# A change to a kernel

A Trainium2 kernel in raw Bass. Each change is traced through the code before it is run; then its result is given, and at the end why.

## The inputs

From the reference program:

~~~python
kernel_name = 'mk_conv_seq_d4_conv_nchw16_r4_045031'
~~~

The reference program's inputs, by name, type and shape:

~~~text
x: float32 [16, 16, 32, 32]
L0_conv_pn_g: float32 [1024]
L0_conv_pn_b: float32 [1024]
L0_conv_Wqk_p: float32 [1024, 2048]
L0_conv_Wv_p: float32 [1024, 1024]
L0_conv_conv_p_w: float32 [128, 1, 3, 3]
L0_conv_conv_p_b: float32 [128]
L0_conv_Wout_p: float32 [1024, 1024]
L0_conv_pln_g: float32 [1024]
L0_conv_pln_b: float32 [1024]
L0_conv_Wqk_w: float32 [1024, 2048]
L0_conv_wn_g: float32 [16384]
L0_conv_wn_b: float32 [16384]
L0_conv_Wv_w: float32 [16384, 1024]
L0_conv_conv_w_w: float32 [128, 1, 3, 3]
L0_conv_conv_w_b: float32 [128]
L0_conv_Wout_w: float32 [1024, 16384]
L1_conv_w1: float32 [16, 16, 3, 3]
L1_conv_b1: float32 [16]
L1_conv_w2: float32 [16, 16, 3, 3]
L1_conv_b2: float32 [16]
L2_conv_w1: float32 [16, 16, 3, 3]
L2_conv_b1: float32 [16]
L2_conv_w2: float32 [16, 16, 3, 3]
L2_conv_b2: float32 [16]
L3_conv_alpha_param: float32 []
L3_conv_beta_param: float32 []
~~~

## The kernel

This version passes the check below. Parts that the changes do not touch are left out, as marked.

~~~python
from contextlib import ExitStack
import concourse.bass as bass
from concourse import mybir
F32 = mybir.dt.float32
FR = mybir.dt.float32r
ALU = mybir.AluOpType
ACT = mybir.ActivationFunctionType
AX = mybir.AxisListType
P = 128
B, C, S = 16, 16, 32
HEADS = 8
PS = 8
PPW = S // PS
TOK = B * PPW * PPW
PD = PS * PS * C
WD = S * S * C
DH = PD // HEADS
KC = PD // P
TT = TOK // P
NBLK = TT * HEADS
BL = B // TT
G = 4
RG = S // G
WP = S + 2
ROWF = WP * B
ROW = S * B
NSLOT = 4
SLOTF = KC * 1024
PREFIX = ["q", "V0", "V1", "k", "V2", "V3", "V4", "v", "V5", "V6", "V7", "o", "wq", "wk"]
NV = WD // P // KC
NO = WD // 1024
V_FIRST = 8
STEPS = 10
NCH = 4
SLOTS = STEPS * NCH
LOOP_FROM = NCH + 3
LOOPS = (SLOTS + 1 - LOOP_FROM) // NCH
LOOP_END = LOOP_FROM + NCH * LOOPS
LN_EPS, D_EPS, DT = 1e-5, 1e-6, 0.01
NCONV = 4
PARAMS = [("pn_g", KC), ("pn_b", KC), ("pln_g", KC), ("pln_b", KC), ("wn_g", P), ("wn_b", P),
          ("cp_w", 9), ("cp_b", 1), ("cw_w", KC), ("cw_b", KC), ("conv_b", NCONV), ("alpha", 1), ("beta", 1),
          ("ident", P), ("mask", P), ("pool", P)]
COL, _at = {}, 0
for _n, _w in PARAMS:
    COL[_n] = (_at, _at + _w)
    _at += _w
NPARAM = _at
UX = ((1, "SV"), (-1, "-SV"))
UY = ((0, "2DV"), (1, "DV"), (-1, "DV"))
UXY = ((2, "DS"), (1, "2DS"), (-1, "-2DS"), (-2, "-DS"))
UYY = ((0, "6DD"), (1, "4DD"), (-1, "4DD"), (2, "DD"), (-2, "DD"))
UXX = ((0, "-2SS"), (2, "SS"), (-2, "SS"))
MATS = ["SV", "-SV", "DV", "2DV", "SS", "-2SS", "DS", "2DS", "-2DS", "-DS", "DD", "4DD", "6DD", "-2DD"]
PW = S + 4
PROW = PW * B
NVM = 2 * len(MATS) * P
def build(nc, x_patch, x_window, x_conv, params, wqk_p, wv_p, wout_p, wqk_w, wv_w, wout_w,
          conv_band, conv_halo, vmats, edge, y_rows, out):
    with ExitStack() as ctx:
        def sb(name, cols):
            return ctx.enter_context(nc.sbuf_tensor(name, [P, cols], F32))
        def sem(name):
            return ctx.enter_context(nc.semaphore(name))
        with ExitStack() as shared:
            vmr = shared.enter_context(nc.sbuf_tensor("vmr", [P, NVM], FR))
            u_parts = shared.enter_context(nc.sbuf_tensor("u_parts", [P, 2 * NCH * PROW], FR))
# ... lines 68 to 72 left out
        reg_a = sb("reg_a", 2048)
        reg_b = sb("reg_b", 2048)
# ... lines 75 to 78 left out
        reg_g = sb("reg_g", 2048)
        small = sb("small", 896)
        bank = ctx.enter_context(nc.psum_tensor("bank", [P, 8, 512], F32))
        def par(name):
            a, b = COL[name]
            return prm[:, a:b]
# ... lines 85 to 98 left out
        xa4 = xa[:, :].rearrange("p (g w b) -> p g w b", g=G, b=B)
        xb4 = reg_d[:, :].rearrange("p (g w b) -> p g w b", g=G, b=B)
        at = [0]
        def sm(cols):
            at[0] += cols
            return small[:, at[0] - cols:at[0]]
# ... lines 105 to 110 left out
        logit, lmax, wexp, wwt, omd, fct, line, ds, nds = (sm(2) for _ in range(9))
# ... lines 112 to 114 left out
        wft = sm(KC * 2 * B)
        ld_patch, ld_prm, ld_win, ld_img = sem("ld_patch"), sem("ld_prm"), sem("ld_win"), sem("ld_img")
        ld_slot = [sem(f"ld_slot{r}") for r in range(NSLOT)]
        ld_band, ld_vm = sem("ld_band"), sem("ld_vm")
# ... lines 119 to 121 left out
        ve = {n: sem("ve_" + n) for n in (
            "order", "consts", "patch_part", "patch_centred", "fl", "win_sums", "win_centred", "win_sq_sums", "xw", "pl_sums",
            "pl_sq_sums", "pln", "negmax", "prob", "pf", "dsl", "stage", "conv", "bank_turn", "img",
            "clip1", "clip2", "slope", "outer", "cross", "kh", "cliph", "diff", "clipd", "u", "pad", "fin", "u0")}
        ac = {n: sem("ac_" + n) for n in (
            "order", "patch_sq", "patch_std", "fl", "win_sq", "win_std", "pl_std", "qkv", "vt", "exp", "pt", "rows",
            "wwk", "wv", "conv", "evac1", "sqr", "lnw", "psq", "w15", "lnd", "inv", "beta", "x3", "hi", "vm")}
        po = {n: sem("po_" + n) for n in ("zero", "stat", "bandz", "padz", "lo", "cxy", "m", "absum", "hn", "nk")}
        halo_x, halo_y = sem("halo_x"), sem("halo_y")
        st_rows, ld_u, st_out = sem("st_rows"), [sem(f"ld_u{x}") for x in range(NCH)], sem("st_out")
        block = ctx.enter_context(nc.Block())
        stat = reg_e
        STATF = KC * B + B
        stat_v = [reg_e[:, 1024 + m * STATF:1024 + (m + 1) * STATF] for m in range(4)]
        CB = (RG + 2) * C
        bands = reg_c[:, 0:3 * NCONV * CB].rearrange("p (m n) -> p m n", n=CB)
        hmats = xw[:, 0:NCONV * P].rearrange("p (m n) -> p m n", n=P)
        halo_of = {0: reg_e[:, :].rearrange("p (g n) -> p g n", g=G), 1: reg_f[:, :].rearrange("p (g n) -> p g n", g=G)}
        la = [NVM + 2 * NCH * PROW]
        def arena(cols):
            la[0] += cols
            return ring[:, la[0] - cols:la[0]]
        u = arena(NCH * PROW).rearrange("p (x w b) -> p x w b", x=NCH, b=B)
        x3 = reg_a[:, :].rearrange("p (x n) -> p x n", x=NCH)
        edge_m = arena(P)
        dual = lambda cols: [arena(cols) for _ in range(2)]
        u_hi = [u_parts[:, c * PROW:(c + 1) * PROW] for c in range(NCH)]
        u_lo = [u_parts[:, (NCH + c) * PROW:(NCH + c + 1) * PROW] for c in range(NCH)]
        u_in = lambda c: u[:, c, 2:S + 2, :]
        vm = ring[:, la[0]:la[0] + NVM]
        fld = dual(5 * ROW)
        sqs = dual(3 * ROW)
        cxy, mxy, slope = dual(ROW), dual(ROW), dual(ROW)
        ab, abs_ = dual(2 * ROW), dual(ROW)
        num = dual(2 * ROW)
# ... lines 157 to 161 left out
        def result(x):
            return kh[x // 2][:, (x % 2) * ROW:(x % 2 + 1) * ROW]
        def mat(name, first):
            n = MATS.index(name) + (0 if first else len(MATS))
            return vmr[:, n * P:(n + 1) * P]
        def slot_ready(eng, k):
            eng.wait_ge(ld_slot[k % NSLOT], 16 * (k // NSLOT + 1))
        k0 = len(PREFIX)
        k1 = k0 + NV - V_FIRST
        U_PREFIX = V_FIRST + 2
        U_V = U_PREFIX + NV - V_FIRST
        U_ALL = U_V + NO
# ... lines 174 to 183 left out
        def _(sp):
# ... lines 185 to 187 left out
            for k, kind in enumerate(PREFIX + ["V"] * NSLOT):
                if k >= NSLOT:
                    sp.wait_ge(*released[k - NSLOT])
                if kind in ("q", "k"):
                    n0 = 0 if kind == "q" else PD
# ... lines 193 to 199 left out
                else:
                    src = wv_w[vslot].rearrange("p (k n) -> p k n", k=KC)
                    vslot += 1
                sp.dma_start(slot[k % NSLOT], src).then_inc(ld_slot[k % NSLOT], 16)
            with sp.Fori(1, (NV - V_FIRST) // NSLOT) as i:
                for m in range(NSLOT):
                    sp.wait_ge(pe["slot_used"], i * NSLOT + (U_PREFIX + m - NSLOT + 1))
                    r = (k0 + m) % NSLOT
                    sp.dma_start(ring[:, r * SLOTF:(r + 1) * SLOTF], wv_w[i * NSLOT + (V_FIRST + m)]).then_inc(ld_slot[r], 16)
            with sp.Fori(0, NO // NSLOT) as i:
                for m in range(NSLOT):
                    sp.wait_ge(pe["slot_used"], i * NSLOT + (U_V + m - NSLOT + 1))
                    r = (k1 + m) % NSLOT
                    sp.dma_start(ring[:, r * SLOTF:(r + 1) * SLOTF], wout_w[i * NSLOT + m]).then_inc(ld_slot[r], 16)
            sp.wait_ge(pe["slot_used"], U_ALL)
            sp.dma_start(vm, vmats).then_inc(ld_vm, 16)
            sp.dma_start(edge_m, edge).then_inc(ld_vm, 16)
            for layer in range(NCONV):
                src, halo, hs = (xa4, halo_of[0], halo_x) if layer % 2 == 0 else (xb4, halo_of[1], halo_y)
                if layer == 0:
                    sp.wait_ge(ve["stage"], NO)
                    sp.wait_ge(po["zero"], 4)
                elif layer % 2 == 0:
                    sp.wait_ge(ve["conv"], G * layer // 2)
                else:
                    sp.wait_ge(ac["conv"], G * (layer + 1) // 2)
                for dw in range(3):
                    sp.dma_start(halo[dw * C:(dw + 1) * C, 1:G, :],
                                 src[P - C:P, 0:G - 1, dw:dw + S, :].rearrange("p g w b -> p g (w b)")).then_inc(hs, 16)
                    sp.dma_start(halo[(3 + dw) * C:(4 + dw) * C, 0:G - 1, :],
                                 src[0:C, 1:G, dw:dw + S, :].rearrange("p g w b -> p g (w b)")).then_inc(hs, 16)
            for g in range(G):
                sp.wait_ge(ve["conv"], G * NCONV // 2 - G + g + 1)
                sp.dma_start(y_rows[:, g * RG:(g + 1) * RG, :].rearrange("c r n -> r c n"),
                             xa4[:, g, 1:S + 1, :].rearrange("p w b -> p (w b)")).then_inc(st_rows, 16)
            sp.wait_ge(st_rows, 16 * G)
            sp.wait_ge(po["padz"], 1)
            for x in range(NCH):
                sp.dma_start(u_in(x).rearrange("p w b -> p (w b)"),
                             y_rows[x * 4:(x + 1) * 4].rearrange("c h n -> (c h) n")).then_inc(ld_u[x], 16)
            for x in range(NCH):
                sp.wait_ge(ve["fin"], x + 1)
                sp.dma_start(out[x * P:(x + 1) * P, :], result(x)).then_inc(st_out, 16)
            sp.wait_ge(st_out, 16 * NCH)
        @block.tensor
        def _(te):
            def used(ins):
                ins.then_inc(pe["slot_used"], 1)
            def all_sum(dst, src, ready, value, signal):
                te.wait_ge(ready, value)
                te.matmul(dst, ones[:, :], src, start=True, stop=True).then_inc(pe[signal], 1)
            def project_t(k, first):
                slot_ready(te, k)
# ... lines 253 to 264 left out
            def thin(k, lhs, b_, n0, start, stop):
                for c in range(KC):
                    for j in range(4):
                        ins = te.matmul(bank[32 * j:32 * j + 32, b_, n0:n0 + 256], lhs(c),
                                        slot[k % NSLOT][:, c, 256 * j:256 * j + 256],
                                        start=start and c == 0, stop=stop and c == KC - 1, skip_group_check=True)
                return ins
            def v_slot(s):
                k = PREFIX.index(f"V{s}")
                slot_ready(te, k)
                used(thin(k, lambda c: xw[:, (s * KC + c) * B:(s * KC + c) * B + 2 * B], 7, 0, s == 0, False))
# ... lines 276 to 354 left out
            te.matmul(bank[:, 3, 0:64], reg_b[:, 0:P], ident.rearrange("p (g b) -> p g b", g=G)[:, :, 0:B],
                      start=True, stop=True).then_inc(pe["ds"], 1)
            with te.Fori(0, (NV - V_FIRST) // NSLOT) as i:
                for m in range(NSLOT):
                    te.wait_ge(ld_slot[(k0 + m) % NSLOT], i * 16 + 16 * ((k0 + m) // NSLOT + 1))
                    te.wait_ge(po["stat"], i * NSLOT + (m + 1))
                    used(thin(k0 + m, lambda c: stat_v[m][:, c * B:(c + 2) * B], 7, 0, False, False))
            with te.Fori(0, NO // NSLOT) as i:
                for m in range(NSLOT):
                    te.wait_ge(ld_slot[(k1 + m) % NSLOT], i * 16 + 16 * ((k1 + m) // NSLOT + 1))
                    te.wait_ge(ve["bank_turn"], i * NSLOT + (m + 1))
                    used(thin(k1 + m, lambda c: wft[:, c * 2 * B:(c + 1) * 2 * B], 4 + m, 0, True, True))
            te.wait_ge(ve["stage"], NO)
            te.wait_ge(ld_band, 16 * (RG + 2))
            for layer in range(NCONV):
                src, halo, hs = (xa4, halo_of[0], halo_x) if layer % 2 == 0 else (xb4, halo_of[1], halo_y)
                b0 = 4 * (layer % 2)
                for g in range(G):
                    if layer:
                        te.wait_ge(ve["conv"] if layer % 2 == 0 else ac["conv"],
                                   G * layer // 2 - G + g + 1 if layer % 2 == 0 else G * (layer // 2) + g + 1)
                    for dw in range(3):
                        te.matmul(bank[:, b0 + g, :], bands[:, layer * 3 + dw, C:C + P],
                                  src[:, g, dw:dw + S, :], start=(dw == 0), stop=False)
                te.wait_ge(hs, 96 * (layer // 2 + 1))
                for g in range(G):
                    te.matmul(bank[:, b0 + g, :], hmats[0:6 * C, layer, :], halo[0:6 * C, g, :],
                              start=False, stop=True).then_inc(pe["conv"], 1)
            def stencil(dst, c, first, terms, ends):
                last = None
                for part in (u_hi[c], u_lo[c]):
                    p3 = part.rearrange("p (w b) -> p w b", b=B)
                    for n, (off, m) in enumerate(terms):
                        last = te.matmul(dst, mat(m, first), p3[:, 2 + off:2 + off + S, :],
                                         start=(part is u_hi[c] and n == 0),
                                         stop=(part is u_lo[c] and n == len(terms) - 1 and not ends))
                    if ends:
                        last = te.matmul(dst.rearrange("p (w b) -> p w b", b=B)[:, 0:S:S - 1, :], mat(ends, first),
                                         p3[:, 2:S + 2:S - 1, :], start=False, stop=part is u_lo[c])
                return last
            def fields(k, c, first, wait):
                b1 = 5 * (c % 2)
                te.wait_ge(po["lo"], k + 1)
                if wait:
                    te.wait_ge(ac["evac1"], k - 1)
                stencil(bank[:, b1, :], c, first, UX, None)
                stencil(bank[:, b1 + 1, :], c, first, UY, None)
                stencil(bank[:, b1 + 2, :], c, first, UXY, None).then_inc(pe["fld1"], 1)
                if wait or c:
                    te.wait_ge(ve["clip2"], k)
                stencil(bank[:, 3, :], c, first, UYY, "-2DD")
                stencil(bank[:, 4, :], c, first, UXX, None).then_inc(pe["fld2"], 1)
            te.wait_ge(ac["vm"], 1)
            te.wait_ge(ld_vm, 32)
            te.wait_ge(ve["conv"], G * NCONV // 2)
            for k in range(4):
                fields(k, k, True, k >= 2)
            with te.Fori(1, STEPS) as i:
                for c in range(NCH):
                    fields(i * NCH + c, c, False, True)
            te.wait_ge(ve["clip2"], SLOTS)
            for x in range(NCH):
                te.wait_ge(ve["pad"], SLOTS - NCH + x + 1)
                te.matmul(bank[:, x, :], edge_m, u_in(x), start=True, stop=True).then_inc(pe["edge"], 1)
        @block.vector
        def _(v):
            n_order = [0]
            def then(ins):
                n_order[0] += 1
                ins.then_inc(ve["order"], 1)
                v.wait_ge(ve["order"], n_order[0])
            def kb(row, k):
                return row.unsqueeze(1).to_broadcast([P, k, row.shape[1]])
# ... lines 428 to 556 left out
            v.wait_ge(ld_img, 16)
            v.wait_ge(po["zero"], 1)
            for t in range(TT):
                tr = reg_b[:, 1024 * (1 - t):1024 * (2 - t)].rearrange("p (w n) -> p w n", n=32)
                then(v.transpose(tr, rows[:, t, :].rearrange("p (r w c) -> p w r c", r=2, w=S)))
                then(v.tensor_tensor(tr, tr, kb(dst[:, t * 32:(t + 1) * 32], S), ALU.mult))
                xv = xa4[:, :, 1:S + 1, t * BL:(t + 1) * BL].rearrange("p g w b -> p w g b")
                v.tensor_tensor(xv, xv, tr.rearrange("p w (g b) -> p w g b", b=BL), ALU.add).then_inc(ve["img"], 1)
            v.wait_ge(ac["wv"], 1)
            wv_s, w0, t1, t2 = (reg_b[:, 256 * n:256 * n + 256] for n in range(4))
# ... lines 567 to 570 left out
            r3 = lambda a: a.rearrange("p (k b) -> p k b", b=2 * B)
            cb = lambda n: par(n).unsqueeze(2).to_broadcast([P, KC, 2 * B])
            then(v.tensor_tensor(r3(t1), r3(t1), cb("cw_w"), ALU.mult))
            then(v.tensor_tensor(r3(t1), r3(t1), cb("cw_b"), ALU.add))
            v.wait_ge(ve["img"], TT)
            v.tensor_tensor(wft, t1, t2, ALU.add).then_inc(ve["bank_turn"], NSLOT)
            with v.Fori(0, NO // NSLOT) as i:
                for m in range(NSLOT):
                    v.wait_ge(pe["slot_used"], i * NSLOT + (U_V + m + 1))
                    tr = reg_b[:, 1024 + 256 * m:1024 + 256 * (m + 1)]
                    v.transpose(tr, bank[:, 4 + m, 0:256]).then_inc(ve["bank_turn"], 1)
                    v.wait_ge(ve["bank_turn"], i * NSLOT + (NSLOT + m + 1))
                    xv = xa4[:, bass.ds(i, 1), 1 + 8 * m:9 + 8 * m, :].rearrange("p g w b -> p (g w) b")
                    v.tensor_tensor(xv, xv, tr.rearrange("p (w b) -> p w b", b=2 * B)[:, :, 0:B],
                                    ALU.add).then_inc(ve["stage"], 1)
            for n in range(G * NCONV // 2):
                layer, g = 1 + 2 * (n // G), n % G
                v.wait_ge(pe["conv"], layer * G + g + 1)
                if n == 0:
                    v.wait_ge(ve["stage"], NO)
                    v.wait_ge(halo_x, 96)
                if n == G:
                    v.wait_ge(ve["conv"], G)
                    v.wait_ge(halo_x, 192)
                v.scalar_tensor_tensor(xa4[:, g, 1:S + 1, :], bank[:, 4 + g, :].rearrange("p (w b) -> p w b", b=B),
                                       par("conv_b")[:, layer:layer + 1], xa4[:, g, 1:S + 1, :],
                                       ALU.add, ALU.add).then_inc(ve["conv"], 1)
            def f(par_, n, m=1):
                return fld[par_][:, n * ROW:(n + m) * ROW]
            def both_ends(c, col, step, apart):
                at = u[:, c, col:col + 1, :]
                return bass.AP(at.tensor, at.offset, [at.ap[0], [apart * B, 2], [step * B, 2], [1, B]])
            def slot_step(k, q, c, new, old, end, first=False):
                n = 1 - q
                if new:
                    v.wait_ge(ac["evac1"], k)
                    v.tensor_scalar(f(n, 0, 3), f(n, 0, 3), 10.0, -10.0, ALU.min, ALU.max).then_inc(ve["clip1"], 1)
                if end:
                    v.wait_ge(ac["beta"], k - 2)
                    v.scalar_tensor_tensor(dif[n], kh[n][:, 0:ROW], par("alpha"), hb[n],
                                           ALU.mult, ALU.add).then_inc(ve["diff"], 1)
                if new:
                    v.wait_ge(pe["fld2"], k)
                    v.tensor_scalar(f(n, 3, 2), bank[:, 3:5, :].rearrange("p x n -> p (x n)"), 10.0, -10.0,
                                    ALU.min, ALU.max).then_inc(ve["clip2"], 1)
                if end:
                    v.wait_ge(ve["diff"], k - 2)
                    v.tensor_scalar(dif[n], dif[n], 1.0, -1.0, ALU.min, ALU.max).then_inc(ve["clipd"], 1)
                if new:
                    v.wait_ge(ac["sqr"], k)
                    v.scalar_tensor_tensor(slope[n], sqs[n][:, 0:ROW], 1.0, sqs[n][:, ROW:2 * ROW],
                                           ALU.add, ALU.add).then_inc(ve["slope"], 1)
                if end:
                    v.wait_ge(ve["clipd"], k - 2)
                    if first:
                        v.wait_ge(ac["x3"], k - 2)
                    v.scalar_tensor_tensor(u_in(c), dif[n].rearrange("p (w b) -> p w b", b=B), DT, u_in(c),
                                           ALU.mult, ALU.add).then_inc(ve["u"], 1)
                if old:
                    v.wait_ge(po["nk"], k - 1)
                    v.wait_ge(po["hn"], k - 1)
                    v.wait_ge(ac["inv"], k - 1)
                    v.tensor_tensor(kh[q], num[q], inv[q], ALU.mult).then_inc(ve["kh"], 1)
                if end:
                    v.wait_ge(ve["u"], k - 2)
                    v.tensor_copy(both_ends(c, 0, 2, PW - 3), both_ends(c, 3, 0, S - 3)).then_inc(ve["pad"], 1)
                if new:
                    v.wait_ge(ve["clip2"], k)
                    v.scalar_tensor_tensor(ab[n], sqs[n][:, 0:2 * ROW], 1.0, f(n, 3, 2),
                                           ALU.add, ALU.mult).then_inc(ve["outer"], 1)
                if old:
                    v.wait_ge(ve["kh"], k - 1)
                    v.tensor_scalar(kh[q], kh[q], 5.0, -5.0, ALU.min, ALU.max).then_inc(ve["cliph"], 1)
                if new:
                    v.wait_ge(po["cxy"], k)
                    v.scalar_tensor_tensor(cxy[n], cxy[n], -2.0, f(n, 2), ALU.mult, ALU.mult).then_inc(ve["cross"], 1)
            for n in ("alpha", "beta"):
                then(v.scalar_tensor_tensor(par(n), par(n), -1.0, par(n), ALU.mult, ALU.max))
            for x in range(NCH):
                v.wait_ge(ld_u[x], 16)
                v.tensor_copy(u[:, x, 0:PW:PW - 1, :], u[:, x, 2:S + 2:S - 1, :]).then_inc(ve["u0"], 1)
            for k in range(1, LOOP_FROM):
                slot_step(k, k % 2, (k - 3) % NCH, True, k > 1, k > 2, True)
            with v.Fori(1, LOOPS + 1) as i:
                for m in range(NCH):
                    slot_step(i * NCH + (m + 3), (m + 3) % 2, m, True, True, True)
            for k in range(LOOP_END, SLOTS + 3):
                slot_step(k, k % 2, (k - 3) % NCH, k <= SLOTS, k <= SLOTS + 1, True)
            for x in range(NCH):
                v.wait_ge(pe["edge"], x + 1)
                v.wait_ge(ac["x3"], x + 1)
                if x == 0:
                    v.wait_ge(ve["diff"], SLOTS)
                v.scalar_tensor_tensor(result(x), bank[:, x, :], 0.7, x3[:, x, :], ALU.mult, ALU.add).then_inc(ve["fin"], 1)
        @block.scalar
        def _(a):
# ... lines 667 to 669 left out
            a.wait_ge(ve["patch_centred"], 1)
            a.activation(reg_b[:, :], reg_a[:, :], ACT.Square).then_inc(ac["patch_sq"], 1)
            a.wait_ge(pe["patch_var"], 1)
            a.activation(rstd_p, bank[:, 1, 0:TOK], ACT.Sqrt, bias=eps_ln, scale=1.0 / PD).then_inc(ac["patch_std"], 1)
            a.wait_ge(ld_prm, 16)
            for c in range(KC):
# ... lines 676 to 691 left out
            for n in range(4):
                a.wait_ge(pe["qkv"], 8 + n + 1)
                a.activation(reg_e[:, n * 512:(n + 1) * 512], bank[:, 4 + n % 2, :], ACT.Copy).then_inc(ac["qkv"], 1)
            for n in range(4):
                a.wait_ge(pe["vt"], n + 1)
                a.activation(reg_f[:, n * 512:(n + 1) * 512], bank[:, 4 + n % 2, :], ACT.Copy).then_inc(ac["vt"], 1)
            a.wait_ge(ve["negmax"], 1)
            for i in range(NBLK):
                a.activation(prob[:, i, :], prob[:, i, :], ACT.Exp, bias=negmax[:, i:i + 1],
                             accum_out=psum_exp[:, i:i + 1]).then_inc(ac["exp"], 1)
            for n in range(4):
                a.wait_ge(pe["pt"], n + 1)
                a.activation(reg_b[:, n * 512:(n + 1) * 512], bank[:, 4 + n % 2, :], ACT.Copy).then_inc(ac["pt"], 1)
            for n in range(4):
                a.wait_ge(pe["out"], n + 1)
                a.activation(reg_c[:, n * 512:(n + 1) * 512], bank[:, 4 + n % 2, :], ACT.Copy).then_inc(ac["rows"], 1)
            a.wait_ge(pe["slot_used"], U_PREFIX)
            a.activation(reg_b[:, 0:256], bank[:, 6, 256:512], ACT.Copy).then_inc(ac["wwk"], 1)
            a.wait_ge(ve["dsl"], 1)
            a.activation(wexp, logit, ACT.Exp).then_inc(ac["wwk"], 1)
            a.wait_ge(pe["slot_used"], U_V)
            a.wait_ge(ve["img"], TT)
            a.activation(reg_b[:, 0:256], bank[:, 7, 0:256], ACT.Copy).then_inc(ac["wv"], 1)
            for n in range(G * NCONV // 2):
                layer, g = 2 * (n // G), n % G
                a.wait_ge(pe["conv"], layer * G + g + 1)
                if n == 0:
                    a.wait_ge(po["zero"], 2)
                if n == G:
                    a.wait_ge(halo_y, 96)
                a.activation(xb4[:, g, 1:S + 1, :], bank[:, g, :].rearrange("p (w b) -> p w b", b=B), ACT.Relu,
                             bias=par("conv_b")[:, layer:layer + 1]).then_inc(ac["conv"], 1)
            def high(k, c, later):
                if not later:
                    a.wait_ge(ve["u0"], c + 1)
                else:
                    a.wait_ge(ve["pad"], k - (NCH - 1))
                    a.wait_ge(pe["fld2"], k - (NCH - 1))
                a.activation(u_hi[c], u[:, c].rearrange("p w b -> p (w b)"), ACT.Copy).then_inc(ac["hi"], 1)
            def evac1(k, n):
                a.wait_ge(pe["fld1"], k)
                a.activation(fld[n][:, 0:3 * ROW], bank[:, 5 * n:5 * n + 3, :].rearrange("p x n -> p (x n)"),
                             ACT.Copy).then_inc(ac["evac1"], 1)
            def slot_step(k, q, new, old, c, ahead):
                n = 1 - q
                if old:
                    a.wait_ge(ac["psq"], k - 1)
                    a.wait_ge(ac["w15"], k - 1)
                    a.activation(den[q], den[q], ACT.Ln, bias=d_eps).then_inc(ac["lnd"], 1)
                if new:
                    a.wait_ge(ve["clip1"], k)
                    a.activation(sqs[n], fld[n][:, 0:3 * ROW], ACT.Square).then_inc(ac["sqr"], 1)
                if old:
                    a.wait_ge(ac["lnd"], k - 1)
                    a.activation(inv[q], den[q], ACT.Exp, scale=-1.0).then_inc(ac["inv"], 1)
                if new:
                    a.wait_ge(ve["slope"], k)
                    a.activation(lnw[n], slope[n], ACT.Ln, bias=d_eps).then_inc(ac["lnw"], 1)
                    a.activation(den[n][:, 0:ROW], slope[n], ACT.Square).then_inc(ac["psq"], 1)
                    a.wait_ge(ac["lnw"], k)
                    a.activation(den[n][:, ROW:2 * ROW], lnw[n], ACT.Exp, bias=ln2, scale=1.5).then_inc(ac["w15"], 1)
                if c is not None:
                    high(k + 1, c, k + 1 >= NCH)
                if ahead:
                    evac1(k + 1, q)
                if old:
                    a.wait_ge(ve["cliph"], k - 1)
                    a.activation(hb[q], kh[q][:, ROW:2 * ROW], ACT.Copy, scale=par("beta")).then_inc(ac["beta"], 1)
            nc.scalar.preload_act_table_set("natural_log_exp_and_others")
            a.wait_ge(ld_vm, 32)
            a.activation(vmr[:, :], vm, ACT.Copy).then_inc(ac["vm"], 1)
            high(0, 0, False)
            high(1, 1, False)
            for x in range(NCH):
                a.wait_ge(ld_u[x], 16)
                a.activation(x3[:, x, :], u_in(x).rearrange("p w b -> p (w b)"), ACT.Copy, scale=0.3).then_inc(ac["x3"], 1)
            evac1(1, 0)
            for k in range(1, LOOP_FROM):
                slot_step(k, k % 2, True, k > 1, (k + 1) % NCH, True)
            with a.Fori(1, LOOPS + 1) as i:
                for m in range(NCH):
# ... lines 773 to 776 left out
        def _(p):
            p.memset(xa[:, :], 0.0).then_inc(po["zero"], 1)
            p.wait_ge(pe["scores"], 4)
            p.memset(reg_d[:, :], 0.0).then_inc(po["zero"], 1)
            p.wait_ge(pe["attn"], 4)
            p.wait_ge(ve["xw"], 1)
            for m in range(NSLOT):
                n = V_FIRST + m
                p.tensor_copy(stat_v[m], xw[:, n * KC * B:n * KC * B + STATF]).then_inc(po["stat"], 1)
            with p.Fori(1, (NV - V_FIRST) // NSLOT) as i:
                for m in range(NSLOT):
                    p.wait_ge(pe["slot_used"], i * NSLOT + (U_PREFIX + m - NSLOT + 1))
                    p.tensor_copy(stat_v[m], xw[:, bass.ds(i * (NSLOT * KC * B) + (V_FIRST + m) * KC * B, STATF)])\
                        .then_inc(po["stat"], 1)
            p.wait_ge(ve["img"], TT)
            p.memset(bands, 0.0).then_inc(po["bandz"], 1)
            p.wait_ge(po["bandz"], 1)
            for r in range(RG):
                p.dma_start(bands[r * C:(r + 1) * C, :, r * C:(r + 3) * C],
                            conv_band.rearrange("c (m n) -> c m n", n=3 * C)).then_inc(ld_band, 16)
            p.wait_ge(pe["slot_used"], U_V)
            p.memset(hmats, 0.0).then_inc(po["bandz"], 1)
            p.wait_ge(po["bandz"], 2)
            halo_src = conv_halo.rearrange("c (s m n) -> c s m n", s=2, n=C)
            p.dma_start(hmats[0:3 * C, :, 0:C], halo_src[:, 0]).then_inc(ld_band, 16)
            p.dma_start(hmats[3 * C:6 * C, :, P - C:P], halo_src[:, 1]).then_inc(ld_band, 16)
            p.memset(reg_e[:, :], 0.0).then_inc(po["zero"], 1)
            p.wait_ge(ve["pf"], 4)
            p.memset(reg_f[:, :], 0.0).then_inc(po["zero"], 1)
            p.wait_ge(pe["slot_used"], U_ALL)
            p.memset(u, 0.0).then_inc(po["padz"], 1)
            def low(k, c):
                p.wait_ge(ac["hi"], k + 1)
                p.tensor_tensor(u_lo[c], u[:, c].rearrange("p w b -> p (w b)"),
                                u_hi[c].bitcast(F32), ALU.subtract).then_inc(po["lo"], 1)
            def slot_step(k, q, c):
                p.wait_ge(ve["clip1"], k)
                p.tensor_tensor(cxy[q], fld[q][:, 0:ROW], fld[q][:, ROW:2 * ROW], ALU.mult).then_inc(po["cxy"], 1)
                p.wait_ge(ve["clip2"], k)
                p.tensor_tensor(mxy[q], fld[q][:, 3 * ROW:4 * ROW], fld[q][:, 4 * ROW:5 * ROW], ALU.mult).then_inc(po["m"], 1)
                p.wait_ge(po["m"], k)
                p.wait_ge(ac["sqr"], k)
                p.tensor_tensor(num[q][:, 0:ROW], mxy[q], sqs[q][:, 2 * ROW:3 * ROW], ALU.subtract).then_inc(po["nk"], 1)
                p.wait_ge(ve["outer"], k)
                p.tensor_tensor(abs_[q], ab[q][:, 0:ROW], ab[q][:, ROW:2 * ROW], ALU.add).then_inc(po["absum"], 1)
                if c is not None:
                    low(k + 1, c)
                p.wait_ge(ve["cross"], k)
                p.wait_ge(po["absum"], k)
                p.tensor_tensor(num[q][:, ROW:2 * ROW], abs_[q], cxy[q], ALU.add).then_inc(po["hn"], 1)
            low(0, 0)
            low(1, 1)
# ... lines 829 to 836 left out
def vertical_operators(np):
    sv = np.eye(S) * 2 + np.eye(S, k=1) + np.eye(S, k=-1)
    dv = np.eye(S, k=1) - np.eye(S, k=-1)
    edge = np.eye(S)
    edge[0], edge[S - 1] = edge[1], edge[S - 2]
    ops = {"SV": sv / 8, "DV": dv / 8, "SS": sv @ sv / 64, "DS": dv @ sv / 64, "DD": dv @ dv / 64}
    def op(name):
        factor = name[:-2]
        return {"": 1, "-": -1}.get(factor) or int(factor), ops[name[-2:]]
    four = lambda m: np.kron(np.eye(P // S), m.T)
    mats = [four(op(n)[0] * op(n)[1]) for n in MATS] + [four(op(n)[0] * op(n)[1] @ edge) for n in MATS]
    return (np.concatenate(mats, 1).astype(np.float32), four(edge).astype(np.float32))
def kernel(**inputs):
# ... lines 850 to 857 left out
    d["x_window"] = x.transpose(2, 3, 1, 0).reshape(P, P * B)
    d["x_conv"] = x.reshape(B, C, G, RG, S).transpose(3, 1, 2, 4, 0).reshape(P, G * ROW)
    L0 = {k[len("L0_conv_"):]: v for k, v in a.items() if k.startswith("L0_conv_")}
    d["wqk_p"], d["wv_p"], d["wout_p"] = L0["Wqk_p"], L0["Wv_p"], L0["Wout_p"]
    d["wqk_w"] = L0["Wqk_w"].reshape(32, 4, KC, 2, PD).transpose(3, 1, 0, 2, 4).reshape(2, P, SLOTF)
    d["wv_w"] = L0["Wv_w"].reshape(P, NV, SLOTF).transpose(1, 0, 2)
    d["wout_w"] = L0["Wout_w"].reshape(4, KC, 32, G, 4, 2, 4, 8, C).transpose(3, 6, 0, 2, 1, 4, 7, 5, 8)\
        .reshape(NO, P, SLOTF)
    by_quadrant = lambda t: np.broadcast_to(t.reshape(1, 4, 32).transpose(0, 2, 1)[:, :, None, :], (4, 32, 2, 4)).reshape(P, KC)
    conv_w = np.stack([a[f"L{l}_conv_w{i}"] for l in (1, 2) for i in (1, 2)])
    conv_b = np.stack([a[f"L{l}_conv_b{i}"] for l in (1, 2) for i in (1, 2)])
    d["conv_band"] = conv_w[:, :, :, ::-1, :].transpose(2, 0, 4, 3, 1).reshape(C, 3 * NCONV * 3 * C)
    d["conv_halo"] = conv_w[:, :, :, 0::2, :].transpose(4, 2, 3, 0, 1).reshape(3 * C, 2 * NCONV * C)
# ... lines 871 to 873 left out
    cols = {
# ... lines 875 to 880 left out
        "conv_b": np.tile(conv_b.T, (RG, 1)),
# ... lines 882 to 891 left out
    for n in ("x_patch", "x_window", "x_conv", "params", "wqk_p", "wv_p", "wout_p", "wqk_w", "wv_w", "wout_w",
# ... lines 893 to 895 left out
        args.append(nc.dram_tensor(n, arrays[n].shape, F32, kind="ExternalInput").ap())
    args.append(nc.dram_tensor("y_rows", (C, S, ROW), F32, kind="Internal").ap())
    args.append(nc.dram_tensor("out", (NCH * P, ROW), F32, kind="ExternalOutput").ap())
# ... lines 899 to 902 left out
~~~

## The check

Each version is built for the chip and then run in the instruction-level simulator with its race detector on. The run must end, and the outputs must be finite and agree with the reference within bounds. A version can fail by a data race, a semaphore race, a deadlock, NaN or inf, wrong values, a read of memory that it has not written, or a refusal by the build. The simulator fills memory that was never written with NaN and refuses most reads of bytes that still belong to an earlier tile.

## Change 1, to the kernel above

~~~diff
--- before.py
+++ after.py
@@ -38,6 +38,16 @@
 LOOP_END = LOOP_FROM + NCH * LOOPS
 LN_EPS, D_EPS, DT = 1e-5, 1e-6, 0.01
 NCONV = 4
+WB = 8
+WAVES = S // WB
+def columns(w, layer):
+    return (0 if w == 0 else WB * w - 1 - layer), (S if w == WAVES - 1 else WB * (w + 1) - 1 - layer)
+def convs_after(s):
+    if s == NO - 1:
+        return [(WAVES - 1, layer) for layer in range(NCONV)]
+    return [(w, s - G + 1 - G * w) for w in range(WAVES - 1) if 0 <= s - G + 1 - G * w < NCONV]
+def pairs_done(w, layer, h):
+    return (w * NCONV // 2 + layer // 2) * 2 + h + 1
 PARAMS = [("pn_g", KC), ("pn_b", KC), ("pln_g", KC), ("pln_b", KC), ("wn_g", P), ("wn_b", P),
           ("cp_w", 9), ("cp_b", 1), ("cw_w", KC), ("cw_b", KC), ("conv_b", NCONV), ("alpha", 1), ("beta", 1),
           ("ident", P), ("mask", P), ("pool", P)]
@@ -134,6 +144,7 @@
         STATF = KC * B + B
         stat_v = [reg_e[:, 1024 + m * STATF:1024 + (m + 1) * STATF] for m in range(4)]
         CB = (RG + 2) * C
+        HALO_INC = 96
         bands = reg_c[:, 0:3 * NCONV * CB].rearrange("p (m n) -> p m n", n=CB)
         hmats = xw[:, 0:NCONV * P].rearrange("p (m n) -> p m n", n=P)
         halo_of = {0: reg_e[:, :].rearrange("p (g n) -> p g n", g=G), 1: reg_f[:, :].rearrange("p (g n) -> p g n", g=G)}
@@ -141,13 +152,14 @@
         def arena(cols):
             la[0] += cols
             return ring[:, la[0] - cols:la[0]]
-        u = arena(NCH * PROW).rearrange("p (x w b) -> p x w b", x=NCH, b=B)
-        x3 = reg_a[:, :].rearrange("p (x n) -> p x n", x=NCH)
+        u = [reg_a[:, x * PROW:(x + 1) * PROW] for x in range(3)] + [reg_g[:, 0:PROW]]
+        u3 = lambda c: u[c].rearrange("p (w b) -> p w b", b=B)
+        x3 = arena(NCH * ROW).rearrange("p (x n) -> p x n", x=NCH)
         edge_m = arena(P)
         dual = lambda cols: [arena(cols) for _ in range(2)]
         u_hi = [u_parts[:, c * PROW:(c + 1) * PROW] for c in range(NCH)]
         u_lo = [u_parts[:, (NCH + c) * PROW:(NCH + c + 1) * PROW] for c in range(NCH)]
-        u_in = lambda c: u[:, c, 2:S + 2, :]
+        u_in = lambda c: u3(c)[:, 2:S + 2, :]
         vm = ring[:, la[0]:la[0] + NVM]
         fld = dual(5 * ROW)
         sqs = dual(3 * ROW)
@@ -211,32 +223,22 @@
                     sp.wait_ge(pe["slot_used"], i * NSLOT + (U_V + m - NSLOT + 1))
                     r = (k1 + m) % NSLOT
                     sp.dma_start(ring[:, r * SLOTF:(r + 1) * SLOTF], wout_w[i * NSLOT + m]).then_inc(ld_slot[r], 16)
-            sp.wait_ge(pe["slot_used"], U_ALL)
-            sp.dma_start(vm, vmats).then_inc(ld_vm, 16)
-            sp.dma_start(edge_m, edge).then_inc(ld_vm, 16)
-            for layer in range(NCONV):
-                src, halo, hs = (xa4, halo_of[0], halo_x) if layer % 2 == 0 else (xb4, halo_of[1], halo_y)
-                if layer == 0:
-                    sp.wait_ge(ve["stage"], NO)
-                    sp.wait_ge(po["zero"], 4)
-                elif layer % 2 == 0:
-                    sp.wait_ge(ve["conv"], G * layer // 2)
-                else:
-                    sp.wait_ge(ac["conv"], G * (layer + 1) // 2)
-                for dw in range(3):
-                    sp.dma_start(halo[dw * C:(dw + 1) * C, 1:G, :],
-                                 src[P - C:P, 0:G - 1, dw:dw + S, :].rearrange("p g w b -> p g (w b)")).then_inc(hs, 16)
-                    sp.dma_start(halo[(3 + dw) * C:(4 + dw) * C, 0:G - 1, :],
-                                 src[0:C, 1:G, dw:dw + S, :].rearrange("p g w b -> p g (w b)")).then_inc(hs, 16)
-            for g in range(G):
-                sp.wait_ge(ve["conv"], G * NCONV // 2 - G + g + 1)
-                sp.dma_start(y_rows[:, g * RG:(g + 1) * RG, :].rearrange("c r n -> r c n"),
-                             xa4[:, g, 1:S + 1, :].rearrange("p w b -> p (w b)")).then_inc(st_rows, 16)
-            sp.wait_ge(st_rows, 16 * G)
-            sp.wait_ge(po["padz"], 1)
-            for x in range(NCH):
-                sp.dma_start(u_in(x).rearrange("p w b -> p (w b)"),
-                             y_rows[x * 4:(x + 1) * 4].rearrange("c h n -> (c h) n")).then_inc(ld_u[x], 16)
+            for part, (w, done) in enumerate(((WAVES - 2, columns(WAVES - 2, NCONV - 1)[1]), (WAVES - 1, S))):
+                a_ = 0 if part == 0 else columns(WAVES - 1, NCONV - 1)[0]
+                for g in range(G):
+                    sp.wait_ge(ve["conv"], pairs_done(w, NCONV - 1, g // 2))
+                    sp.dma_start(y_rows[:, g * RG:(g + 1) * RG, a_ * B:done * B].rearrange("c r n -> r c n"),
+                                 xa4[:, g, 1 + a_:1 + done, :].rearrange("p w b -> p (w b)")).then_inc(st_rows, 16)
+                sp.wait_ge(st_rows, 16 * G * (part + 1))
+                if part == 0:
+                    sp.wait_ge(po["padz"], 1)
+                for x in range(NCH):
+                    sp.dma_start(u[x][:, (2 + a_) * B:(2 + done) * B],
+                                 y_rows[x * 4:(x + 1) * 4, :, a_ * B:done * B].rearrange("c h n -> (c h) n")).then_inc(ld_u[x], 16)
+                if part == 0:
+                    sp.wait_ge(pe["slot_used"], U_ALL)
+                    sp.dma_start(vm, vmats).then_inc(ld_vm, 16)
+                    sp.dma_start(edge_m, edge).then_inc(ld_vm, 16)
             for x in range(NCH):
                 sp.wait_ge(ve["fin"], x + 1)
                 sp.dma_start(out[x * P:(x + 1) * P, :], result(x)).then_inc(st_out, 16)
@@ -359,27 +361,35 @@
                     te.wait_ge(ld_slot[(k0 + m) % NSLOT], i * 16 + 16 * ((k0 + m) // NSLOT + 1))
                     te.wait_ge(po["stat"], i * NSLOT + (m + 1))
                     used(thin(k0 + m, lambda c: stat_v[m][:, c * B:(c + 2) * B], 7, 0, False, False))
-            with te.Fori(0, NO // NSLOT) as i:
-                for m in range(NSLOT):
-                    te.wait_ge(ld_slot[(k1 + m) % NSLOT], i * 16 + 16 * ((k1 + m) // NSLOT + 1))
-                    te.wait_ge(ve["bank_turn"], i * NSLOT + (m + 1))
-                    used(thin(k1 + m, lambda c: wft[:, c * 2 * B:(c + 1) * 2 * B], 4 + m, 0, True, True))
-            te.wait_ge(ve["stage"], NO)
-            te.wait_ge(ld_band, 16 * (RG + 2))
-            for layer in range(NCONV):
+            def conv(w, layer):
+                a_, b_ = columns(w, layer)
                 src, halo, hs = (xa4, halo_of[0], halo_x) if layer % 2 == 0 else (xb4, halo_of[1], halo_y)
-                b0 = 4 * (layer % 2)
+                out_ = lambda g: bank[:, g, 0:(b_ - a_) * B]
                 for g in range(G):
-                    if layer:
-                        te.wait_ge(ve["conv"] if layer % 2 == 0 else ac["conv"],
-                                   G * layer // 2 - G + g + 1 if layer % 2 == 0 else G * (layer // 2) + g + 1)
+                    if layer % 2:
+                        te.wait_ge(ac["conv"], pairs_done(w, layer - 1, g // 2))
+                    elif layer:
+                        te.wait_ge(ve["conv"], pairs_done(w, layer - 1, g // 2))
+                    elif w:
+                        te.wait_ge(ve["conv"], pairs_done(w - 1, NCONV - 1, g // 2))
                     for dw in range(3):
-                        te.matmul(bank[:, b0 + g, :], bands[:, layer * 3 + dw, C:C + P],
-                                  src[:, g, dw:dw + S, :], start=(dw == 0), stop=False)
-                te.wait_ge(hs, 96 * (layer // 2 + 1))
+                        te.matmul(out_(g), bands[:, layer * 3 + dw, C:C + P],
+                                  src[:, g, a_ + dw:b_ + dw, :], start=(dw == 0), stop=False)
+                te.wait_ge(hs, HALO_INC * (w * NCONV // 2 + layer // 2 + 1))
                 for g in range(G):
-                    te.matmul(bank[:, b0 + g, :], hmats[0:6 * C, layer, :], halo[0:6 * C, g, :],
+                    te.matmul(out_(g), hmats[0:6 * C, layer, :], halo[0:6 * C, g, a_ * B:b_ * B],
                               start=False, stop=True).then_inc(pe["conv"], 1)
+            for s_ in range(NO):
+                i, m = s_ // NSLOT, s_ % NSLOT
+                te.wait_ge(ld_slot[(k1 + m) % NSLOT], 16 * i + 16 * ((k1 + m) // NSLOT + 1))
+                te.wait_ge(ve["bank_turn"], s_ + 1)
+                used(thin(k1 + m, lambda c: wft[:, c * 2 * B:(c + 1) * 2 * B], 4 + m, 0, True, True))
+                for w, layer in convs_after(s_):
+                    if layer == 0:
+                        te.wait_ge(ve["stage"], G * (w + 1))
+                    if (w, layer) == (0, 0):
+                        te.wait_ge(ld_band, 16 * (RG + 2))
+                    conv(w, layer)
             def stencil(dst, c, first, terms, ends):
                 last = None
                 for part in (u_hi[c], u_lo[c]):
@@ -406,7 +416,7 @@
                 stencil(bank[:, 4, :], c, first, UXX, None).then_inc(pe["fld2"], 1)
             te.wait_ge(ac["vm"], 1)
             te.wait_ge(ld_vm, 32)
-            te.wait_ge(ve["conv"], G * NCONV // 2)
+            te.wait_ge(ve["conv"], pairs_done(WAVES - 1, NCONV - 1, 1))
             for k in range(4):
                 fields(k, k, True, k >= 2)
             with te.Fori(1, STEPS) as i:
@@ -574,31 +584,30 @@
             then(v.tensor_tensor(r3(t1), r3(t1), cb("cw_b"), ALU.add))
             v.wait_ge(ve["img"], TT)
             v.tensor_tensor(wft, t1, t2, ALU.add).then_inc(ve["bank_turn"], NSLOT)
-            with v.Fori(0, NO // NSLOT) as i:
-                for m in range(NSLOT):
-                    v.wait_ge(pe["slot_used"], i * NSLOT + (U_V + m + 1))
-                    tr = reg_b[:, 1024 + 256 * m:1024 + 256 * (m + 1)]
-                    v.transpose(tr, bank[:, 4 + m, 0:256]).then_inc(ve["bank_turn"], 1)
-                    v.wait_ge(ve["bank_turn"], i * NSLOT + (NSLOT + m + 1))
-                    xv = xa4[:, bass.ds(i, 1), 1 + 8 * m:9 + 8 * m, :].rearrange("p g w b -> p (g w) b")
-                    v.tensor_tensor(xv, xv, tr.rearrange("p (w b) -> p w b", b=2 * B)[:, :, 0:B],
-                                    ALU.add).then_inc(ve["stage"], 1)
-            for n in range(G * NCONV // 2):
-                layer, g = 1 + 2 * (n // G), n % G
-                v.wait_ge(pe["conv"], layer * G + g + 1)
-                if n == 0:
-                    v.wait_ge(ve["stage"], NO)
-                    v.wait_ge(halo_x, 96)
-                if n == G:
-                    v.wait_ge(ve["conv"], G)
-                    v.wait_ge(halo_x, 192)
-                v.scalar_tensor_tensor(xa4[:, g, 1:S + 1, :], bank[:, 4 + g, :].rearrange("p (w b) -> p w b", b=B),
-                                       par("conv_b")[:, layer:layer + 1], xa4[:, g, 1:S + 1, :],
-                                       ALU.add, ALU.add).then_inc(ve["conv"], 1)
+            def conv(w, layer):
+                a_, b_ = columns(w, layer)
+                for h in range(2):
+                    v.wait_ge(pe["conv"], (w * NCONV + layer) * G + 2 * h + 2)
+                    xv = xa4[:, 2 * h:2 * h + 2, 1 + a_:1 + b_, :]
+                    v.scalar_tensor_tensor(
+                        xv, bank[:, 2 * h:2 * h + 2, 0:(b_ - a_) * B].rearrange("p g (w b) -> p g w b", b=B),
+                        par("conv_b")[:, layer:layer + 1], xv, ALU.add, ALU.add).then_inc(ve["conv"], 1)
+            for s_ in range(NO):
+                i, m = s_ // NSLOT, s_ % NSLOT
+                v.wait_ge(pe["slot_used"], U_V + s_ + 1)
+                tr = reg_b[:, 1024 + 256 * m:1024 + 256 * (m + 1)]
+                v.transpose(tr, bank[:, 4 + m, 0:256]).then_inc(ve["bank_turn"], 1)
+                v.wait_ge(ve["bank_turn"], s_ + NSLOT + 1)
+                xv = xa4[:, m, 1 + WB * i:1 + WB * (i + 1), :]
+                v.tensor_tensor(xv, xv, tr.rearrange("p (w b) -> p w b", b=2 * B)[:, :, 0:B],
+                                ALU.add).then_inc(ve["stage"], 1)
+                for w, layer in convs_after(s_):
+                    if layer % 2:
+                        conv(w, layer)
             def f(par_, n, m=1):
                 return fld[par_][:, n * ROW:(n + m) * ROW]
             def both_ends(c, col, step, apart):
-                at = u[:, c, col:col + 1, :]
+                at = u3(c)[:, col:col + 1, :]
                 return bass.AP(at.tensor, at.offset, [at.ap[0], [apart * B, 2], [step * B, 2], [1, B]])
             def slot_step(k, q, c, new, old, end, first=False):
                 n = 1 - q
@@ -647,8 +656,8 @@
             for n in ("alpha", "beta"):
                 then(v.scalar_tensor_tensor(par(n), par(n), -1.0, par(n), ALU.mult, ALU.max))
             for x in range(NCH):
-                v.wait_ge(ld_u[x], 16)
-                v.tensor_copy(u[:, x, 0:PW:PW - 1, :], u[:, x, 2:S + 2:S - 1, :]).then_inc(ve["u0"], 1)
+                v.wait_ge(ld_u[x], 32)
+                v.tensor_copy(u3(x)[:, 0:PW:PW - 1, :], u3(x)[:, 2:S + 2:S - 1, :]).then_inc(ve["u0"], 1)
             for k in range(1, LOOP_FROM):
                 slot_step(k, k % 2, (k - 3) % NCH, True, k > 1, k > 2, True)
             with v.Fori(1, LOOPS + 1) as i:
@@ -712,22 +721,35 @@
             a.wait_ge(pe["slot_used"], U_V)
             a.wait_ge(ve["img"], TT)
             a.activation(reg_b[:, 0:256], bank[:, 7, 0:256], ACT.Copy).then_inc(ac["wv"], 1)
-            for n in range(G * NCONV // 2):
-                layer, g = 2 * (n // G), n % G
-                a.wait_ge(pe["conv"], layer * G + g + 1)
-                if n == 0:
-                    a.wait_ge(po["zero"], 2)
-                if n == G:
-                    a.wait_ge(halo_y, 96)
-                a.activation(xb4[:, g, 1:S + 1, :], bank[:, g, :].rearrange("p (w b) -> p w b", b=B), ACT.Relu,
-                             bias=par("conv_b")[:, layer:layer + 1]).then_inc(ac["conv"], 1)
+            a.wait_ge(po["zero"], 4)
+            for w, layer in [c for s_ in range(NO) for c in convs_after(s_)]:
+                a_, b_ = columns(w, layer)
+                src, halo, hs = (xa4, halo_of[0], halo_x) if layer % 2 == 0 else (xb4, halo_of[1], halo_y)
+                if layer == 0:
+                    a.wait_ge(ve["stage"], G * (w + 1))
+                elif layer % 2 == 0:
+                    a.wait_ge(ve["conv"], pairs_done(w, layer - 1, 1))
+                else:
+                    a.wait_ge(ac["conv"], pairs_done(w, layer - 1, 1))
+                for dw in range(3):
+                    a.dma_start(halo[dw * C:(dw + 1) * C, 1:G, a_ * B:b_ * B],
+                                src[P - C:P, 0:G - 1, a_ + dw:b_ + dw, :].rearrange("p g w b -> p g (w b)")).then_inc(hs, 16)
+                    a.dma_start(halo[(3 + dw) * C:(4 + dw) * C, 0:G - 1, a_ * B:b_ * B],
+                                src[0:C, 1:G, a_ + dw:b_ + dw, :].rearrange("p g w b -> p g (w b)")).then_inc(hs, 16)
+                if layer % 2:
+                    continue
+                for h in range(2):
+                    a.wait_ge(pe["conv"], (w * NCONV + layer) * G + 2 * h + 2)
+                    a.activation(xb4[:, 2 * h:2 * h + 2, 1 + a_:1 + b_, :],
+                                 bank[:, 2 * h:2 * h + 2, 0:(b_ - a_) * B].rearrange("p g (w b) -> p g w b", b=B),
+                                 ACT.Relu, bias=par("conv_b")[:, layer:layer + 1]).then_inc(ac["conv"], 1)
             def high(k, c, later):
                 if not later:
                     a.wait_ge(ve["u0"], c + 1)
                 else:
                     a.wait_ge(ve["pad"], k - (NCH - 1))
                     a.wait_ge(pe["fld2"], k - (NCH - 1))
-                a.activation(u_hi[c], u[:, c].rearrange("p w b -> p (w b)"), ACT.Copy).then_inc(ac["hi"], 1)
+                a.activation(u_hi[c], u[c], ACT.Copy).then_inc(ac["hi"], 1)
             def evac1(k, n):
                 a.wait_ge(pe["fld1"], k)
                 a.activation(fld[n][:, 0:3 * ROW], bank[:, 5 * n:5 * n + 3, :].rearrange("p x n -> p (x n)"),
@@ -803,11 +825,12 @@
             p.memset(reg_e[:, :], 0.0).then_inc(po["zero"], 1)
             p.wait_ge(ve["pf"], 4)
             p.memset(reg_f[:, :], 0.0).then_inc(po["zero"], 1)
+            p.memset(reg_a[:, :], 0.0)
+            p.memset(reg_g[:, :], 0.0).then_inc(po["padz"], 1)
             p.wait_ge(pe["slot_used"], U_ALL)
-            p.memset(u, 0.0).then_inc(po["padz"], 1)
             def low(k, c):
                 p.wait_ge(ac["hi"], k + 1)
-                p.tensor_tensor(u_lo[c], u[:, c].rearrange("p w b -> p (w b)"),
+                p.tensor_tensor(u_lo[c], u[c],
                                 u_hi[c].bitcast(F32), ALU.subtract).then_inc(po["lo"], 1)
             def slot_step(k, q, c):
                 p.wait_ge(ve["clip1"], k)
@@ -861,7 +884,7 @@
     d["wqk_p"], d["wv_p"], d["wout_p"] = L0["Wqk_p"], L0["Wv_p"], L0["Wout_p"]
     d["wqk_w"] = L0["Wqk_w"].reshape(32, 4, KC, 2, PD).transpose(3, 1, 0, 2, 4).reshape(2, P, SLOTF)
     d["wv_w"] = L0["Wv_w"].reshape(P, NV, SLOTF).transpose(1, 0, 2)
-    d["wout_w"] = L0["Wout_w"].reshape(4, KC, 32, G, 4, 2, 4, 8, C).transpose(3, 6, 0, 2, 1, 4, 7, 5, 8)\
+    d["wout_w"] = L0["Wout_w"].reshape(4, KC, 32, G, 4, 2, 4, 8, C).transpose(6, 3, 0, 2, 1, 4, 7, 5, 8)\
         .reshape(NO, P, SLOTF)
     by_quadrant = lambda t: np.broadcast_to(t.reshape(1, 4, 32).transpose(0, 2, 1)[:, :, None, :], (4, 32, 2, 4)).reshape(P, KC)
     conv_w = np.stack([a[f"L{l}_conv_w{i}"] for l in (1, 2) for i in (1, 2)])
~~~

### Trace

1. The diff, hunk by hunk.
- Constants: adds `WB = 8`, `WAVES = 4`, `columns`, `convs_after`, `pairs_done`.
- `HALO_INC = 96`.
- `u` moves from the ring to `reg_a` (three channels) and `reg_g` (one); `x3` moves from `reg_a` to the ring.
- SP: halo DMAs leave. Stores to `y_rows` and loads of `u` come in two column parts, so `ld_u[x]` receives two increments; the `vm`/`edge_m` loads move after part 0.
- TE: conv waves are interleaved with the wout slots; conv uses banks 0-3 only.
- TE: the final conv wait becomes `pairs_done(3, 3, 1)`.
- Vector: unrolled staging, conv by pairs of groups; `both_ends` uses `u3`.
- Vector pad copy: `ld_u[x]` wait becomes 32.
- ACT: issues halo DMAs, evacuates pairs; `high` reads `u[c]`.
- Pool: zeroes `reg_a` and `reg_g`, with `padz` on the second only.
- Host: `wout_w` axes 3 and 6 swapped.

2. Schedule. NO is 16384/1024 = 16. `convs_after(3)` gives (0,0), 4 gives (0,1), 6 gives (0,3), 7 gives (1,0), 14 gives (2,3), and 15 gives (3,0) to (3,3). The order is lexicographic, so the vector and ACT target `(w * NCONV + layer) * G + 2 * h + 2` agrees with the PE's count of four per conv: 2 and 4 for (0,0), 18 and 20 for (1,0), 62 and 64 for (3,3). `pairs_done` gives 1, 2 for (0,0), 5, 6 for (1,0) and 16 at the end. Both `ac["conv"]` and `ve["conv"]` rise four per wave, which agrees.

3. Are the skewed columns right? Wave 0 outputs columns 0-6, 0-5, 0-4, 0-3 by layer; wave 1 outputs 7-14, 6-13, 5-12, 4-11; wave 3 ends at 31 and starts at 23, 22, 21, 20. Conv (0,0) reads up to column 7, staged by slots 0-3. Conv (1,0) reads column 6, which (0,1) left raw. Conv (1,1) reads xb column 5, which (0,2) did not overwrite since it wrote 0-4. Conv (1,2) reads xa column 4, not yet touched by (0,3). The dependencies hold, and the widest output, 12 columns, is 192 fp32 in a bank.

4. Staging. Slot s now means column block s//4, group s%4, and `xa4[:, m, 1 + WB * i:1 + WB * (i + 1), :]` agrees with the host's `transpose(6, 3, ...)`. TE's `s_ + 1` against an initial `bank_turn` of 4 reaches slot 4 only after the transpose of slot 0, which empties bank 4. No fault.

5. Can banks 0-3 be overwritten before evacuation? Layer 1 waits `ac["conv"]` of layer 0 for the same pair, layer 2 waits `ve["conv"]` of layer 1, layer 3 waits `ac["conv"]` of layer 2, and the next wave waits `ve["conv"]` of layer 3. Every reader has finished before `start=(dw == 0)`.

6. Halo. The vector's old waits on `halo_x` before rewriting xa are removed. Is the halo DMA still reading xa when (0,1) is added? The add waits for `pe["conv"]` of layer 1, and the PE waited `hs` for layer 0 before that. The same chain protects xb against the `halo_y` reads. Six DMAs make 96. ACT issues the next set on either semaphore only after a PE count that follows the wait on the prior set, so these waits take only totals that one set can reach.

7. Deadlock? ACT waits stage 4, issues the halo, waits PE. At slot 4 the vector finishes staging, then waits PE (0,1), which needs `ac["conv"]` and `halo_y`, both from ACT without the vector. The loop at s=15 steps through its four layers in the same pattern. No cycle is seen.

8. Zeroing. `p.memset(reg_a[:, :], 0.0)` has no increment; the `reg_g` memset after it does. The GPSIMD page of the Trainium skill has each Q7 core finish its share of one instruction before starting the next, and completion needs all eight cores, so `padz` at 1 covers both. Earlier users of `reg_a` and `reg_g` are partly in left-out lines; Pool has already waited `ve["img"]` and U_V. The new `u` takes 3*576 = 1728 of 2048 columns and 576 of `reg_g`, which fits.

9. Store and load parts. Part 0 covers columns 0-19 after (2,3); part 1 covers 20-31 after (3,3). Wave 3 writes xa from column 20 up, so part 0's reads are disjoint. `st_rows` totals are 64 and 128, which SP waits in full.

10. Who reads `ld_u[x]`? SP issues `.then_inc(ld_u[x], 16)` in part 0 for columns 0-19 and again in part 1 for columns 20-31, with no wait on `ld_u` between. The vector's pad copy was raised to `v.wait_ge(ld_u[x], 32)`. ACT has its own consumer, outside the diff: `a.wait_ge(ld_u[x], 16)` before `a.activation(x3[:, x, :], u_in(x)...)`, which reads all 32 columns. Does something else order it? For x=0 and x=1, `high(0, 0, False)` and `high(1, 1, False)` wait `ve["u0"]` 1 and 2, and the vector reached those after `ld_u[0]` and `ld_u[1]` stood at 32. Those two close.

11. For x=2, ACT has waited `ld_vm` 32, `u0` 2 and its own counts. The vector's copy for x=2 increments `u0` to 3, which ACT does not wait for before x3. `ld_u[2]` at 16 may thus be met by part 0 alone, leaving columns 20-31 unloaded. The DMA page of the Trainium skill warns that two DMAs in flight sharing one semaphore make such a threshold ambiguous, and that one queue gives no completion order. Part 0 of x=2 is never waited for before part 1 is issued: `st_rows` at 128 concerns the stores only. The same holds for x=3.

12. Consequences. The increment of part 1 on `ld_u[2]` is unordered with ACT's wait for 16, and the activation also reads bytes that part 1 writes without order. In a benign timing the values may still be right, since by the time x=0 and x=1 are loaded, x=2 is nearly so; the ordering fault exists on every schedule.

13. Remaining places. `x3` in the ring is written after `ld_vm`, which follows U_ALL, so no weight slot is live there. `both_ends` takes its base and offset from `u3(c)`, so its strides stay right. The vector's pad copy waits for both parts.

14. Weighing. Waves, banks and halos close. The one fault is ACT's stale wait of 16 on a semaphore that now gets two unordered increments of 16. It shows as an ambiguous wait first, at the wait for x=2, and one instruction later as a data race on `u[2]`. The forecast is a semaphore race, with the data race as the near alternative.

Verdict before the run: it fails with a semaphore race (chance of passing: 4 in 100).

### Result

The version failed with a data race.

~~~text
RaceCondition: Single-core race (core 0)
READ(reg_a) without proper synchronization with prior op WRITE(reg_a) that updates ld_u2 to 32, but this READ only waited on ld_u2 >= 16. The prior op is SDMA packets on HWDGE queue of SP (qSPDynamicHW) engines 0,1,2,3,4,5,6,7,8,9,10,11,12,13,14,15 (#56 on engine 0).
Prior Instruction I-176 :  SP DMACopy out=[dt.float32@reg_a_set+1504:[[2048, 128], [1, 192]]] in=[dt.float32@y_rows_set+131392:[[512, 128], [1, 192]]] queue=qSPDynamicHW mode=Copy oob_is_err=True cce_op=AluOpType.bypass single_packet=False ant_dge_precooked=True  update:S[ld_u2]+=16
Current Instruction I-3118 : ACT Activation wait:S[ld_u2]>=16 out=[dt.float32@ring_set+9216:[[32768, 128], [1, 512]]] in=[dt.float32@reg_a_set+1184:[[2048, 128], [1, 512]], 0, 0.3, 0] func=ActivationFunctionType.Copy  update:S[ac_x3]++1
~~~

## Trying a fix

Steps 10 and 11 found this fault. The message shows I-3118, ACT's x3 activation for x=2, reading reg_a from 1184 under ld_u2 >= 16, while I-176, part 1, writes 192 columns from 1504 and brings ld_u2 to 32. ACT must wait for both loads, 32 in all.

~~~diff
--- before.py
+++ after.py
@@ -786,5 +786,5 @@
             high(1, 1, False)
             for x in range(NCH):
-                a.wait_ge(ld_u[x], 16)
+                a.wait_ge(ld_u[x], 32)
                 a.activation(x3[:, x, :], u_in(x).rearrange("p w b -> p (w b)"), ACT.Copy, scale=0.3).then_inc(ac["x3"], 1)
             evac1(1, 0)
~~~

At 32 both loads of a channel have landed in full, so the activation reads columns 0-31 in order and no increment remains uncounted. The loads do not depend on x3, so the longer wait closes no cycle, and no space total changes. The vector's wait is already 32. The remaining risk is a second fault in the diffusion steps, which the stopped run had not reached, with users of reg_a or reg_g in left-out lines; it weighs little. Chance of passing: 86 in 100.

The patched version passed the check.

The run confirms that a count of 32 removes the race and that this version passes the check; the patched version was not run on a chip. The patch cures the fault, adds no order beyond the need, and keeps the waves and both load parts. One place remains to look at: `p.memset(reg_a[:, :], 0.0)` carries no increment of its own, and `padz` rises only after the `reg_g` memset. The check accepts that.

## Why change 1 failed

The deciding rule, from the Trainium skill's DMA page, is that only the full count means the data has landed. Before the change one DMA filled each channel, so 16 was the whole count. A chip could be harmed too: 16 can be met with part 1 missing, and `x3` would take stale columns, such as the memset's zeros. That outcome was not run.

The trace in hindsight. Steps 10 and 11 reached the right lines, the right engine and the first unprotected channel, x=2. Step 12 rightly adds that the activation reads bytes that part 1 writes without order. What missed is the forecast in step 14, "It shows as an ambiguous wait first", which assumes without a check that the semaphore would be reported before the memory.

The fault is in the code. The increment of part 1 is ordered neither after ACT's wait for 16 nor after the increments of part 0. The read and the write overlap with no wait on ACT between them for x=2, and that is what the message reports. The wait for 32 in the patched version counts every increment and so closes the data race.

Step 8 closed `padz`: the GPSIMD page has a core start the next instruction after finishing its share, and completion needs all eight cores. No run shows a fault there.

To carry over. When one load is split into several DMAs that can be in flight together on one semaphore, find every consumer on every engine, including those outside the diff. Each one that nothing else orders after the DMAs it needs must wait for their full total. A count of 16 does not prove even that the first part has landed, because increments of both parts can fill it. Where a low threshold leaves an overlapping read and write unordered, the fault reported may be the data race, as it was here.
